# A change to a kernel

A Trainium2 kernel in raw Bass. Each change is traced through the code before it is run; then its result is given, and at the end why.

## The inputs

The reference program's inputs, by name, type and shape:

~~~text
x: float32 [8, 256, 288]
cond_1152: float32 [8, 288]
L0_cond_qkv_w: float32 [288, 864]
L0_cond_qkv_b: float32 [864]
L0_cond_proj_w: float32 [288, 288]
L0_cond_proj_b: float32 [288]
L0_cond_fc1_w: float32 [288, 1152]
L0_cond_fc1_b: float32 [1152]
L0_cond_fc2_w: float32 [1152, 288]
L0_cond_fc2_b: float32 [288]
L0_cond_ada_w: float32 [288, 1728]
L0_cond_ada_b: float32 [1728]
L1_cond_g1: float32 [1]
L1_cond_g2: float32 [1]
L1_cond_qkv_w: float32 [864, 288]
L1_cond_qkv_b: float32 [864]
L1_cond_qg: float32 [1]
L1_cond_kg: float32 [1]
L1_cond_proj_w: float32 [288, 288]
L1_cond_proj_b: float32 [288]
L1_cond_fc1_w: float32 [1152, 288]
L1_cond_fc1_b: float32 [1152]
L1_cond_fc2_w: float32 [288, 1152]
L1_cond_fc2_b: float32 [288]
L1_cond_ada_w: float32 [1728, 288]
L1_cond_ada_b: float32 [1728]
~~~

## The kernel

This version passes the check below. Parts that the changes do not touch are left out, as marked.

~~~python
from contextlib import ExitStack
import numpy as np
import concourse.bass as bass
from concourse import mybir
F32 = mybir.dt.float32
F32R = mybir.dt.float32r
U32 = mybir.dt.uint32
I32 = mybir.dt.int32
ALU = mybir.AluOpType
ACT = mybir.ActivationFunctionType
AX = mybir.AxisListType
P = 128
NB = 8
NU = 2 * NB
TOK = 256
NT = TOK // P
D = 288
H = 16
DH = D // H
# ... lines 20 to 22 left out
GH, NG = 4, 4
# ... lines 24 to 28 left out
BLK = BH * DH
QKW = 2 * D
KDATA = 3 * DH
KMAX = KDATA + 8
KSUM = KMAX + 1
# ... lines 34 to 42 left out
M0, M1, S0, S1, V0, V1, W0, W1 = range(8)
PASSES = ((0, 0, P), (1, 1, P), (0, 3, P), (1, 4, P), (3, 0, P), (4, 1, P), (2, 2, KREM))
COL_BLOCKS = ((0, BLK), (BLK, 2 * BLK), (2 * BLK, 3 * BLK), (3 * BLK, 4 * BLK), (4 * BLK, QKW))
def wait(eng, sem, value):
    if value > 0:
        eng.wait_ge(sem, value)
def is_unit(u):
    return 0 <= u < NU
def layer_of(u):
    return u // NB
# ... lines 53 to 63 left out
    rows = [(3, 0, 0, 0, 4, 0, DH), (3, 72, 1, 0, 3, 0, DH), (3, 126, 1, 3, 1, 0, 2),
            (4, 0, 1, 3, 1, 2, 16), (4, 16, 2, 0, 4, 0, DH), (4, 88, 3, 0, 2, 0, DH), (4, 124, 3, 2, 1, 0, 4)]
# ... lines 66 to 74 left out
def build(nc, A, out):
    with ExitStack() as ctx:
        sb = lambda name, shape, dt=F32: ctx.enter_context(nc.sbuf_tensor(name, shape, dt))
        sem = lambda name: ctx.enter_context(nc.semaphore(name))
# ... lines 79 to 107 left out
        stack = sb("stack", [P, 2, 2, H // 2 * TOK], F32R)
# ... lines 109 to 116 left out
        nm = sb("nm", [2 * H, TOK], F32R)
# ... lines 118 to 122 left out
        with ExitStack() as at:
            sw = lambda name, shape, dt=F32R: at.enter_context(nc.sbuf_tensor(name, shape, dt))
            wqkv = sw("wqkv", [P, 5, 3 * D])
            wproj = sw("wproj", [P, 5, D])
# ... lines 127 to 131 left out
        with ExitStack() as at:
            sw = lambda name, shape: at.enter_context(nc.sbuf_tensor(name, shape, F32))
# ... lines 134 to 137 left out
        with ExitStack() as at:
            sw = lambda name, shape: at.enter_context(nc.sbuf_tensor(name, shape, F32))
# ... lines 140 to 149 left out
        ps = ctx.enter_context(nc.psum_tensor("ps", [P, 8, 512], F32))
        x_mid = nc.dram_tensor("x_mid", (NB, TOK, D), F32, kind="Internal").ap()
# ... lines 152 to 162 left out
        wt_done, wr_done = sem("wt_done"), sem("wr_done")
        xp_in, xr_in = sem("xp_in"), [sem("xr_in0"), sem("xr_in1")]
        gate_a_in, gate_m_in = sem("gate_a_in"), sem("gate_m_in")
        stack_in, nm_in, v_in = ([sem(f"{s}{p}") for p in range(2)] for s in ("stack_in", "nm_in", "v_in"))
        v_out, stored = sem("v_out"), sem("stored")
        bn_done, aggr_done, var_done, rstd_done = (sem(s) for s in ("bn_done", "aggr_done", "var_done", "rstd_done"))
        z_done, zt_ps, y_done, hi_done, rem_done, lo_done = (
            sem(s) for s in ("z_done", "zt_ps", "y_done", "hi_done", "rem_done", "lo_done"))
        qk_ps, qkr_ps, qkh_done, qkl_done = (sem(s) for s in ("qk_ps", "qkr_ps", "qkh_done", "qkl_done"))
# ... lines 172 to 174 left out
        ordq_done, ordk_done, wide_done = sem("ordq_done"), sem("ordk_done"), sem("wide_done")
        mx_ps, mx_done, nt_ps, nm_done = (sem(s) for s in ("mx_ps", "mx_done", "nt_ps", "nm_done"))
        sc_ps, exp_done, av_ps, osb_done = (sem(s) for s in ("sc_ps", "exp_done", "av_ps", "osb_done"))
        ot_ps, rcp_done, orow_done, or_ps, ohi_done, olo_done = (
            sem(s) for s in ("ot_ps", "rcp_done", "orow_done", "or_ps", "ohi_done", "olo_done"))
        pj_ps, gated_done, x_att = (sem(s) for s in ("pj_ps", "gated_done", "x_att"))
        f1_ps, gelu_done, ghi_done, glo_done = (sem(s) for s in ("f1_ps", "gelu_done", "ghi_done", "glo_done"))
        f2_ps, f2g_done, x_mlp = (sem(s) for s in ("f2_ps", "f2g_done", "x_mlp"))
        def q_of(u, phase):
            return NORM_AT[("attention", "mlp")[phase], u]
# ... lines 185 to 190 left out
        def _(sp):
# ... lines 192 to 206 left out
            def load_wqkv(layer):
                for blk, slot in ((0, 3), (1, 4), (2, 2)):
                    to, w = wqkv_raw[:, slot, :], A[f"wqkv{layer}"][:, blk, :]
# ... lines 210 to 213 left out
            def load_wproj(layer):
                w = A[f"wproj{layer}"]
                heads = w.rearrange("(j e) g n -> g j e n", j=GH)
                for slot, row, g, j, nj, d, nd in PROJ_ROWS:
                    src = heads[g, j:j + nj, d:d + nd, :] if nj > 1 else heads[g, j, d:d + nd, :]
                    sp.dma_start(wproj_raw[row:row + nj * nd, slot, :], src).then_inc(wp_in, 16)
                for row in (3 * REM, 3 * REM + 1):
                    sp.dma_start(wproj_raw[row:row + 1, 2, :], w[DH:DH + 1, 0, :]).then_inc(wp_in, 16)
# ... lines 222 to 224 left out
            def load_xp(u):
                b = u % NB
                if u > 0:
                    sp.wait_ge(z_done, 4 * q_of(u - 1, 0) + 4)
                for half in range(NT):
                    if layer_of(u) == 0:
                        src = A["x"][b, P * half:P * half + P, :].rearrange("(j r) d -> r j d", r=H)
                    else:
                        sp.wait_ge(stored, 16 * (b + 1))
                        src = x_mid[b, P * half:P * half + P, :]
                    sp.dma_start(xp[:, half, :], src).then_inc(xp_in, 16)
            def load_xr(u):
# ... lines 237 to 239 left out
                src = A["x"] if layer_of(u) == 0 else x_mid
                sp.dma_start(xr[:, u % 2, :, :], src[b].rearrange("(t p) d -> p t d", p=P)).then_inc(xr_in[u % 2], 16)
            def load_gate_a(u):
                wait(sp, gated_done, 2 * u)
                sp.dma_start(gate_a[:, :], gates_dram[layer_of(u), u % NB, 0, :].partition_broadcast(P)).then_inc(gate_a_in, 16)
            def load_gate_m(u):
                wait(sp, f2g_done, 2 * u)
# ... lines 247 to 251 left out
            def store_gates(layer):
                sp.wait_ge(rows_set, 2 * layer + 2)
                wait(sp, tanh_done, layer)
                sp.dma_start(gates_dram[layer].rearrange("b g d -> b (g d)"), ada_rows[layer]).then_inc(gates_out, 16)
            def stack_rows(u, side):
                par = u % 2 if layer_of(u) == 1 else 0
                if u <= NB:
                    wait(sp, ordq_done, 2 * u)
                    wait(sp, ordk_done, 2 * u)
# ... lines 261 to 263 left out
                for half in range(2):
                    for part, tile in enumerate((qk_h, qk_h, qk_l) if side == 0 else (qk_h, qk_l, qk_h)):
                        if tile is qk_l:
                            sp.wait_ge(qkl_done, 3 * u + 1 + side)
                        rows = slice(64 * half + DH * part, 64 * half + DH * part + DH)
                        cols = tile[0:BLK, 2 * TOK * side:2 * TOK * (side + 1)]
                        if layer_of(u) == 0:
                            to = stack[rows, par, side, 0:14 * P].rearrange("d (h a t) -> d h a t", h=7, a=2)
                            src = cols.rearrange("r (a f t) -> r a f t", a=2, f=2)[:, :, half, :]
                        else:
                            to = stack[rows, par, side, 0:7 * TOK].rearrange("d (h t) -> d h t", h=7)
                            src = cols[:, half * TOK:(half + 1) * TOK]
                        sp.dma_start(to.bitcast(F32), src.bitcast(F32)).then_inc(stacked(u)[0], 16)
            def stack_tail(u):
                par = u % 2 if layer_of(u) == 1 else 0
                sp.wait_ge(qkh_done, 3 * u + 3)
                sp.wait_ge(qkl_done, 3 * u + 3)
                for side in range(2):
                    for half in range(2):
                        for part, tile in enumerate((qk_h, qk_h, qk_l) if side == 0 else (qk_h, qk_l, qk_h)):
                            rows = slice(64 * half + DH * part, 64 * half + DH * part + DH)
                            if layer_of(u) == 0:
                                to = stack[rows, par, side, 14 * P:16 * P].rearrange("d (h t) -> d h t", h=2)
                                src = tile[2 * DH * side:2 * DH * (side + 1), 4 * TOK + half * P:4 * TOK + (half + 1) * P]
                            else:
                                to = stack[rows, par, side, 7 * TOK:8 * TOK]
                                src = tile[2 * DH * side + half:2 * DH * (side + 1):2, 4 * TOK:5 * TOK]
                            sp.dma_start(to.bitcast(F32), src.bitcast(F32)).then_inc(stacked(u)[0], 16)
            def clear_pattern(u):
# ... lines 293 to 296 left out
                for half in range(2):
                    sp.dma_start(stack[64 * half + KDATA:64 * half + KMAX, u % 2, 1, :].rearrange("p (h t) -> p h t", t=P).bitcast(F32),
                                 apart_r[:, 2, :].unsqueeze(1).to_broadcast([8, H, P]).bitcast(F32)).then_inc(zero_in[u % 2], 16)
            def v_to_groups(u):
                par = u % 2
                sp.wait_ge(v_done, 2 * u + 2)
                wait(sp, v_in[par], 16 * (u // 2))
                for half in range(2):
                    sp.dma_start(v_dram[par].rearrange("(j f r) d -> f r j d", f=2, r=H)[half], v_row[:, half, :]).then_inc(v_out, 16)
                sp.wait_ge(v_out, 32 * u + 32)
                wait(sp, av_ps, 4 * (u - 1))
                sp.dma_start(v_sb[:, par, :, 0:DH],
                             v_dram[par].rearrange("(j g) (h d) -> h j g d", j=8, h=H)).then_inc(v_in[par], 16)
# ... lines 310 to 319 left out
            for half in range(2):
                for side in range(2):
                    sp.dma_start(stack[64 * half + KDATA:64 * half + KMAX, 0, side, :].rearrange("p (h t) -> p h t", t=P).bitcast(F32),
                                 apart_r[:, side, :].unsqueeze(1).to_broadcast([8, H, P]).bitcast(F32)).then_inc(fill_in, 16)
                sp.dma_start(stack[64 * half + KMAX:64 * half + KSUM, 0, 1, :].rearrange("p (h t) -> p h t", t=P).bitcast(F32),
                             ones_r[0:1, :].unsqueeze(1).to_broadcast([1, H, P]).bitcast(F32)).then_inc(fill_in, 16)
            def step(n):
# ... lines 327 to 333 left out
                if O == 7:
                    sp.wait_ge(pj_ps, 2 * NB)
# ... lines 336 to 377 left out
        def _(pool):
            def norm_scale(u, phase):
                q = q_of(u, phase)
                k = phase
# ... lines 382 to 393 left out
            def h_lo(u, phase):
                q = q_of(u, phase)
                pool.wait_ge(hi_done, q + 1)
                pool.tensor_tensor(hs[:, phase, 3:5, :], y[:, 0:2, :], hs[:, phase, 0:2, :].bitcast(F32),
                                   ALU.subtract).then_inc(lo_done, 1)
            def add_attention(u, t):
                pool.wait_ge(gated_done, 2 * u + t + 1)
# ... lines 401 to 410 left out
            def qk_norm(u, t):
                m = u - NB
                pool.wait_ge(rs_chain, 12 * m + 12)
                main = qk_row[:, t, 0:4 * BLK].rearrange("p (b d h) -> p b d h", b=4, d=DH)
                scale = rs[:, t, 0:28].rearrange("p (b h) -> p b h", b=4)
                pool.tensor_tensor(main, main, scale.unsqueeze(2).to_broadcast([P, 4, DH, 7]), ALU.mult)
                rest = qk_row[:, t, 4 * BLK:QKW].rearrange("p (s d i) -> p s d i", s=2, d=DH)
                scale = rs[:, t, 28:32].rearrange("p (s i) -> p s i", s=2)
                pool.tensor_tensor(rest, rest, scale.unsqueeze(2).to_broadcast([P, 2, DH, 2]), ALU.mult).then_inc(norm_done, 1)
# ... lines 420 to 424 left out
            def w2_low(layer, c):
                m = slice(3 * c, 3 * c + 3)
                pool.wait_ge(w2_hi, 3 * layer + c + 1)
                pool.tensor_tensor(w2[:, 1, m, :], w2_raw[:, 1, m, :], w2[:, 0, m, :].bitcast(F32), ALU.subtract).then_inc(w2_lo, 1)
            def step(n):
# ... lines 430 to 442 left out
                if R == 8:
                    blocks_low(wqkv_raw, wqkv, 1, wq_hi, wq_lo)
                if O == 7:
                    blocks_low(wproj_raw, wproj, 1, wp_hi, wp_lo)
                if O == 8:
                    blocks_low(w1_raw, w1, 1, w1_hi, w1_lo)
                if is_unit(G):
                    add_mlp(G, 1)
                if is_unit(O):
# ... lines 452 to 464 stand in the diff
                    blocks_low(w1_raw, w1, 0, w1_hi, w1_lo)
                if n == 0:
                    for c in range(3):
                        w2_low(0, c)
            pool.memset(floor[:, :], EPS0)
            pool.memset(neg_half[:, :], -0.5).then_inc(pool_set, 1)
            pool.wait_ge(pool_set, 1)
            pool.memset(stack[:, 0, :, :].rearrange("p a t -> p (a t)").bitcast(F32), 0.0)
            pool.memset(v_sb[:, :, :, DH + 1:32].rearrange("p a t e -> p (a t) e"), 0.0)
            pool.memset(v_sb[:, :, :, DH:DH + 1].rearrange("p a t e -> p (a t) e"), 1.0).then_inc(set_up, 1)
            blocks_low(wqkv_raw, wqkv, 0, wq_hi, wq_lo)
# ... lines 476 to 478 left out
        def _(act):
            def blocks_high(raw, w, layer, w_in, dmas, hi, tmp, width):
# ... lines 481 to 483 left out
                for c in range(0, width, QKW):
                    end = min(c + QKW, width)
                    wait(act, wr_done, tmp)
                    act.activation(sq[0:KREM, 0:end - c].bitcast(F32R), raw[0:KREM, 2, c:end], ACT.Copy).then_inc(wt_done, 1)
                    tmp += 1
            def w2_high(layer):
                act.wait_ge(w2_in, 48 * (layer + 1))
                for c in range(3):
                    m = slice(3 * c, 3 * c + 3)
                    act.activation(w2[:, 0, m, :], w2_raw[:, 1, m, :], ACT.Copy).then_inc(w2_hi, 1)
            def modulate(u, phase):
                q = q_of(u, phase)
                wait(act, rem_done, q)
                wait(act, lo_done, q)
                act.wait_ge(mod_set, (1 if phase == 0 else 2) if layer_of(u) == 0 else 3)
                for blk in range(3):
                    rows = P if blk < 2 else 3 * REM
                    act.wait_ge(zt_ps, 2 * q + (1 if blk < 2 else 2))
                    src = ps[0:rows, M0, blk * TOK:(blk + 1) * TOK] if blk < 2 else ps[0:rows, M1, 0:TOK]
                    b = u % NB
                    act.activation(y[0:rows, blk, :], src, ACT.Identity, bias=mod[0:rows, layer_of(u), 2 * phase, blk, b:b + 1],
                                   scale=mod[0:rows, layer_of(u), 2 * phase + 1, blk, b:b + 1]).then_inc(y_done, 1)
            def qk_high(u, part):
# ... lines 507 to 512 left out
                rows, cols = (BLK, 2 * TOK) if part < 2 else (4 * DH, TOK)
                bank = (S0, S1, S0)[part] if layer_of(u) == 0 else W1
                act.activation(qk_h[0:rows, 2 * TOK * part:2 * TOK * part + cols], ps[0:rows, bank, 0:cols], ACT.Copy,
                               scale=qk_gain[0:rows, layer_of(u), part:part + 1]).then_inc(qkh_done, 1)
            def row_out(u, i):
                m = u - NB
                act.wait_ge(qkr_ps, 4 * m + i + 1)
                if i == 0:
                    wait(act, ht_ps, 3 * m)
                    act.wait_ge(v_out, 32 * NB)
                act.activation(qk_row[:, i // 2, (i % 2) * D:(i % 2 + 1) * D], ps[:, (S0, S1)[i % 2], 0:D], ACT.Copy).then_inc(row_done, 1)
            def squares(u, t):
                m = u - NB
                act.wait_ge(row_done, 4 * m + 2 * t + 2)
                wait(act, ss_done, 2 * m + t)
                if t == 0 and u in (NB, NB + 2, NB + 3):
                    act.wait_ge(wr_done, {NB: 7, NB + 2: 8, NB + 3: 10}[u])
                act.activation(sq[:, :], qk_row[:, t, :], ACT.Square).then_inc(sq_done, 1)
            def values_out(u, t):
                act.wait_ge(v_ps, 2 * u + t + 1)
                if layer_of(u) == 0:
                    wait(act, v_out, 32 * u)
                    act.activation(v_row[:, t, :], ps[:, (V0, V1)[t], 0:D], ACT.Copy).then_inc(v_done, 1)
                else:
                    wait(act, av_ps, 4 * (u - 1))
                    act.activation(v_sb[:, u % 2, t * H:(t + 1) * H, 0:DH],
                                   ps[:, (V0, V1)[t], 0:D].rearrange("p (h d) -> p h d", h=H), ACT.Copy).then_inc(v_done, 1)
            def exps(u, e):
                i = n_half(u) + e
                act.wait_ge(sc_ps, i + 1)
                if layer_of(u) == 0:
                    wait(act, av_ps, 4 * (u - 1) + e // 2 + 1)
# ... lines 545 to 550 left out
                act.activation(prob[:, i % RING, :], ps[:, (S0, S1)[e % 2], :], ACT.Exp).then_inc(exp_done, 1)
            def o_copy(u, g):
                act.wait_ge(av_ps, 4 * u + g + 1)
                wait(act, ot_ps, 2 * u)
                act.activation(o_sb[:, g, :], ps[:, (V0, V1)[g % 2], (g // 2) * TOK:(g // 2 + 1) * TOK], ACT.Copy).then_inc(osb_done, 1)
            def o_high(u):
                act.wait_ge(or_ps, 2 * u + 1)
                wait(act, f1_ps, NM * u)
                act.activation(hs[:, 1, 0:2, :].rearrange("p a t -> p (a t)"), ps[:, M0, :], ACT.Copy).then_inc(ohi_done, 1)
                act.wait_ge(or_ps, 2 * u + 2)
                act.activation(hs[0:3 * REM, 1, 2, :], ps[0:3 * REM, M1, 0:TOK], ACT.Copy).then_inc(ohi_done, 1)
            def gelu(u, m):
                act.wait_ge(f1_ps, NM * u + m + 1)
                if m % 3 == 0:
                    wait(act, glo_done, 3 * u + m // 3 - 1)
                func = ACT.Gelu if layer_of(u) == 0 else ACT.Gelu_apprx_tanh
                act.activation(g_y[:, (u + m // 3) % 2, m % 3, :], ps[:, (W0, W1)[m % 2], 0:TOK], func).then_inc(gelu_done, 1)
            def g_high(u, j):
                act.wait_ge(gelu_done, NM * u + 3 * j + 3)
                wait(act, f2_ps, 2 * u)
# ... lines 571 to 588 stand in the diff
                    act.wait_ge(fill_in, 16 * 6)
                    wait(act, sc_ps, n_half(u))
                groups = slice(8 * part, 8 * part + 8)
                act.activation(stack[:, 1, 0, :].rearrange("p (r h j) -> p r h j", r=H, h=H)[:, groups, :, :],
                               stack[:, 0, 0, :].rearrange("p (h r j) -> p r h j", r=H, h=H)[:, groups, :, :].bitcast(F32),
                               ACT.Copy).then_inc(ordq_done, 1)
            def step(n):
# ... lines 596 to 631 left out
                if R == 8:
                    blocks_high(wqkv_raw, wqkv, 1, wq_in, WQ_DMAS, wq_hi, 5, 3 * D)
                if O == 7:
                    act.wait_ge(ss_done, 2 * (R - NB))
                    blocks_high(wproj_raw, wproj, 1, wp_in, WP_DMAS, wp_hi, 7, D)
# ... lines 637 to 653 left out
                for i in range(pieces):
# ... lines 655 to 660 left out
                        if i in (1, 3, 4):
                            qk_high(R, (1, 3, 4).index(i))
                        elif i >= 5:
                            values_out(R, i - 5)
                    else:
                        if i < 4:
# ... lines 667 to 674 stand in the diff
                if is_unit(O):
                    g_high(O, 2)
                if G == 7:
                    w2_high(1)
                if n == -2:
                    act.wait_ge(b2_chain, 2)
                    blocks_high(wproj_raw, wproj, 0, wp_in, WP_DMAS, wp_hi, 2, D)
# ... lines 682 to 689 left out
            blocks_high(wqkv_raw, wqkv, 0, wq_in, WQ_DMAS, wq_hi, 0, 3 * D)
# ... lines 691 to 693 left out
        def _(dve):
# ... lines 695 to 701 left out
            def conditions(layer, part):
                dve.wait_ge(ada_ps, 1 if (layer, part) == (0, 0) else 3 * layer + 3)
                for phase in ((0,) if layer == 0 and part == 0 else (1,) if layer == 0 else (0, 1)):
                    if layer == 1 and part == 1:
                        break
                    src = ps[:, W0, 6 * NB * phase:6 * NB * (phase + 1)].rearrange("p (k c b) -> p k c b", k=2, c=3)
                    shift, scale = mod[:, layer, 2 * phase, :, :], mod[:, layer, 2 * phase + 1, :, :]
                    dve.tensor_copy(shift[:, 0:2, :], src[:, 0, 0:2, :])
                    for r in range(3):
                        rows = slice(REM * r, REM * r + REM)
                        dve.tensor_copy(shift[rows, 2, :], src[0:REM, 0, 2, :])
                    for rows, of, blks in [(slice(0, P), slice(0, P), slice(0, 2))] + [
                            (slice(REM * r, REM * r + REM), slice(0, REM), slice(2, 3)) for r in range(3)]:
                        if layer == 0:
                            last = dve.tensor_scalar(scale[rows, blks, :], src[of, 1, blks, :], 1.0, None, ALU.add)
                        else:
                            last = dve.tensor_scalar(scale[rows, blks, :], src[of, 1, blks, :], 1.0, gains[of, phase:phase + 1],
# ... lines 719 to 721 left out
            def gate_rows(layer):
                dve.wait_ge(ada_ps, 3 * layer + 3)
                for i in range(2):
                    src = ps[0:NB, W0, 96:96 + D] if i == 0 else ps[0:NB, W1, 0:D]
                    dve.tensor_copy(ada_rows[layer][:, i * D:(i + 1) * D], src).then_inc(rows_set, 1)
            def stats(u, phase):
                q = q_of(u, phase)
                for t in range(NT):
                    if phase == 0:
                        if t == 0:
                            dve.wait_ge(xp_in, 32 * (u + 1))
                        src = xp[:, t, :]
                    else:
                        dve.wait_ge(x_att, 2 * u + t + 1)
                        src = xr[:, u % 2, t, :]
                    dve.bn_stats(bn[:, phase, t, :], src).then_inc(bn_done, 1)
                for t in range(NT):
                    dve.wait_ge(bn_done, 2 * q + t + 1)
                    dve.bn_aggr(mv[:, phase, t, :], bn[:, phase, t, :]).then_inc(aggr_done, 1)
            def normalize(u, phase):
                q = q_of(u, phase)
                dve.wait_ge(rstd_done, q + 1)
                wait(dve, zt_ps, 2 * q)
                for t in range(NT):
                    src = xp[:, t, :] if phase == 0 else xr[:, u % 2, t, :]
                    rest = z[:, t, 2 * P:ZW].rearrange("p (a r) -> p a r", a=3)
                    wide = src[:, 2 * P:D].unsqueeze(1).to_broadcast([P, 3, REM])
                    for to, x_in in ((z[:, t, 0:2 * P], src[:, 0:2 * P]), (rest, wide)):
                        if layer_of(u) == 0:
                            ins = dve.tensor_scalar(to, x_in, mv[:, phase, t, 0:1], rstd[:, phase, t:t + 1],
                                                    ALU.subtract, ALU.mult)
                        else:
                            ins = dve.tensor_scalar(to, x_in, rstd[:, phase, t:t + 1], None, ALU.mult)
                        ins.then_inc(z_done, 1)
            def h_hi(u, phase):
                q = q_of(u, phase)
                dve.wait_ge(y_done, 3 * q + 3)
                if phase == 0:
                    wait(dve, v_ps, 2 * u)
                else:
                    dve.wait_ge(pj_ps, 2 * u + 2)
                dve.tensor_copy(hs[:, phase, 0:3, :], y[:, :, :]).then_inc(hi_done, 1)
                dve.wait_ge(hi_done, q + 1)
                low = slice(2 * REM, 3 * REM)
                dve.tensor_tensor(hs[low, phase, 2, :], y[low, 2, :], hs[low, phase, 2, :].bitcast(F32),
                                  ALU.subtract).then_inc(rem_done, 1)
            def qk_low(u, part):
                dve.wait_ge(qkh_done, 3 * u + part + 1)
                rows, cols = (BLK, 2 * TOK) if part < 2 else (4 * DH, TOK)
                bank = (S0, S1, S0)[part] if layer_of(u) == 0 else W1
                at = slice(2 * TOK * part, 2 * TOK * part + cols)
                dve.scalar_tensor_tensor(out=qk_l[0:rows, at], in0=ps[0:rows, bank, 0:cols],
                                         scalar=qk_gain[0:rows, layer_of(u), part:part + 1], in1=qk_h[0:rows, at].bitcast(F32),
                                         op0=ALU.mult, op1=ALU.subtract).then_inc(qkl_done, 1)
            def head_sums(u, t):
                m = u - NB
                dve.wait_ge(sq_done, 2 * m + t + 1)
                if t == 0:
                    wait(dve, norm_done, 2 * m)
                dve.tensor_reduce(ss[:, t, 0:28].rearrange("p (b h) -> p b h", b=4),
                                  sq[:, 0:4 * BLK].rearrange("p (b d h) -> p b h d", b=4, d=DH), AX.X, ALU.add)
                dve.tensor_reduce(ss[:, t, 28:32].rearrange("p (s i) -> p s i", s=2),
                                  sq[:, 4 * BLK:QKW].rearrange("p (s d i) -> p s i d", s=2, d=DH),
                                  AX.X, ALU.add).then_inc(ss_done, 1)
# ... lines 786 to 803 left out
            def maxima(u, e):
                dve.wait_ge(mx_ps, n_half(u) + e + 1)
                if e == 0:
                    wait(dve, nt_ps, u)
                src = ps[:, (M0, M1)[e % 2], :]
                if layer_of(u) == 0:
                    at = H * (e % 2) + 4 * (e // 2)
                    dve.tensor_reduce(mx[:, at:at + 4], src.rearrange("p (c t) -> p c t", c=4), AX.X, ALU.max).then_inc(mx_done, 1)
                else:
                    at = 8 * (e % 2) + e // 2
                    dve.tensor_reduce(mx[:, at:NT * H:H], src.rearrange("p (a t) -> p a t", a=NT), AX.X, ALU.max).then_inc(mx_done, 1)
            def order_k(u, part):
                if part == 0:
                    dve.wait_ge(*stacked(u))
                    dve.wait_ge(fill_in, 16 * 6)
                    wait(dve, sc_ps, n_half(u))
                groups = slice(8 * part, 8 * part + 8)
                dve.tensor_copy(stack[:, 1, 1, :].rearrange("p (r h j) -> p r h j", r=H, h=H)[:, groups, :, :],
                                stack[:, 0, 1, :].rearrange("p (h r j) -> p r h j", r=H, h=H)[:, groups, :, :].bitcast(F32)
                                ).then_inc(ordk_done, 1)
            def o_normalize(u):
                for t in range(NT):
                    dve.wait_ge(ot_ps, 2 * u + t + 1)
                    o = ps[:, (V0, V1)[t], :].rearrange("p (h e) -> p h e", h=H)
                    dve.reciprocal(rcp[:, t, :], o[:, :, DH]).then_inc(rcp_done, 1)
                wait(dve, or_ps, 2 * u)
                for t in range(NT):
                    dve.wait_ge(rcp_done, 2 * u + t + 1)
                    o = ps[:, (V0, V1)[t], :].rearrange("p (h e) -> p h e", h=H)
                    dve.tensor_tensor(o_row[:, t, 0:D].rearrange("p (h d) -> p h d", h=H), o[:, :, 0:DH],
                                      rcp[:, t, :].unsqueeze(2).to_broadcast([P, H, DH]), ALU.mult).then_inc(orow_done, 1)
                dve.wait_ge(orow_done, 2 * u + 2)
                dve.tensor_copy(o_row[:, :, D:ZW].rearrange("p t (a r) -> p t a r", a=2),
                                o_row[:, :, 2 * P:D].unsqueeze(2).to_broadcast([P, NT, 2, REM])).then_inc(wide_done, 1)
            def o_low(u):
                dve.wait_ge(ohi_done, 2 * u + 1)
                dve.tensor_tensor(hs[:, 1, 3:5, :].rearrange("p a t -> p (a t)"), ps[:, M0, :],
                                  hs[:, 1, 0:2, :].rearrange("p a t -> p (a t)").bitcast(F32), ALU.subtract).then_inc(olo_done, 1)
                dve.wait_ge(ohi_done, 2 * u + 2)
                low = slice(2 * REM, 3 * REM)
                dve.tensor_tensor(hs[low, 1, 2, :], ps[low, M1, 0:TOK], hs[low, 1, 2, :].bitcast(F32),
                                  ALU.subtract).then_inc(olo_done, 1)
            def gated(u, t):
                dve.wait_ge(pj_ps, 2 * u + t + 1)
                if t == 0:
                    dve.wait_ge(gate_a_in, 16 * (u + 1))
                wait(dve, x_mlp, 2 * (u - 2) + t + 1 if u >= 2 else 0)
                dve.tensor_tensor(res[:, t, :], ps[:, (M0, M1)[t], 0:D], gate_a[:, :], ALU.mult).then_inc(gated_done, 1)
            def mlp_gated(u, t):
# ... lines 853 to 855 left out
                wait(dve, x_att, 2 * min(u + 1, NU - 1) + t + 1)
                dve.tensor_tensor(res[:, t, :], ps[:, (W0, W1)[t], 0:D], gate_m[:, :], ALU.mult).then_inc(f2g_done, 1)
            def step(n):
# ... lines 859 to 872 left out
                if is_unit(O):
                    gated(O, 0)
                if is_unit(R):
                    normalize(R, 0)
                if is_unit(O):
                    gated(O, 1)
# ... lines 879 to 904 stand in the diff
                        maxima(X, 2 * k + 1)
# ... lines 906 to 913 stand in the diff
                    conditions(0, 1)
                    gate_rows(0)
                if n == -1:
                    conditions(1, 0)
                    gate_rows(1)
# ... lines 919 to 926 left out
            for side in range(2):
                dve.tensor_copy(apart_r[:, side, :].rearrange("p (r j) -> p r j", j=TG),
                                apart[:, side, :].rearrange("p (j g) -> p g j", j=TG)[:, 0:H, :])
# ... lines 930 to 951 left out
            blocks_rest(wqkv_raw, wqkv, 0, 3 * D)
# ... lines 953 to 961 left out
        def _(pe):
            def condition(layer, part):
# ... lines 964 to 978 left out
                for phase in phases:
                    for kind in range(2 * phase, 2 * phase + 2):
                        for blk in range(3):
                            at = 6 * NB * phase + ((kind % 2) * 3 + blk) * NB
# ... lines 983 to 998 left out
            def transpose_z(u, phase):
                q = q_of(u, phase)
                pe.wait_ge(z_done, 4 * q + 4)
                wait(pe, y_done, 3 * q)
                for blk in range(2):
                    for t in range(NT):
                        ins = pe.transpose(ps[:, M0, blk * TOK + t * P:blk * TOK + (t + 1) * P],
                                           z[:, t, blk * P:(blk + 1) * P], ident[:, :])
                ins.then_inc(zt_ps, 1)
                for t in range(NT):
                    ins = pe.transpose(ps[0:3 * REM, M1, t * P:(t + 1) * P],
                                       z[:, t, 2 * P:ZW], ident[:, :])
                ins.then_inc(zt_ps, 1)
            def o_transpose(u):
                pe.wait_ge(osb_done, 4 * u + 4)
                pe.wait_ge(v_done, 2 * min(u + 3, NU))
                for t in range(NT):
                    for g in range(4):
                        ins = pe.transpose(ps[:, (V0, V1)[t], g * P:(g + 1) * P], o_sb[:, g, t * P:(t + 1) * P], ident[:, :])
# ... lines 1018 to 1046 stand in the diff
                to = ps[0:hi - lo, at[0], at[1]:at[1] + TOK]
# ... lines 1048 to 1053 stand in the diff
            def qk_rows(u, i):
# ... lines 1055 to 1061 stand in the diff
                else:
                    wait(pe, v_done, 2 * u)
                rows_product((V0, V1)[t], 0, t, wqkv, slice(2 * D, 3 * D)).then_inc(v_ps, 1)
            def heads_transpose(u, part):
                m = u - NB
                if part == 0:
# ... lines 1068 to 1077 left out
            def tile_group(half, side, r, rows):
                return stack[64 * half:64 * half + rows, 1, side, r * P:(r + 1) * P]
            def max_scores(u, k):
                par = u % 2
# ... lines 1082 to 1085 left out
                if k == 0:
                    if layer_of(u) == 1:
                        pe.wait_ge(*stacked(u))
                        if u < NB + 2:
                            pe.wait_ge(zero_in[par], 32)
                    if is_unit(u - 2):
                        pe.wait_ge(y_done, 3 * q_of(u - 2, 1) + 3)
                    elif is_unit(u + 1):
                        pe.wait_ge(y_done, 3 * q_of(u + 1, 0) + 3)
                else:
                    pe.wait_ge(mx_done, base + 2 * k)
                if layer_of(u) == 0:
                    for c in range(4):
                        for half in range(2):
                            ins = pe.matmul(ps[:, (M0, M1)[half], c * P:(c + 1) * P], tile_group(half, 0, 4 * k + c, KMAX),
                                            tile_group(half, 1, 4 * k + c, KMAX), start=True, stop=True)
                            if c == 3:
                                ins.then_inc(mx_ps, 1)
                else:
                    for t in range(NT):
                        for half in range(2):
                            rows = slice(64 * half, 64 * half + KMAX)
                            ins = pe.matmul(ps[:, (M0, M1)[half], t * TOK:(t + 1) * TOK],
                                            stack[rows, par, 0, k * TOK + t * P:k * TOK + (t + 1) * P],
                                            stack[rows, par, 1, k * TOK:(k + 1) * TOK], start=True, stop=True)
                            if t == 1:
                                ins.then_inc(mx_ps, 1)
            def transpose_max(u):
                pe.wait_ge(mx_done, n_half(u + 1))
                if layer_of(u) == 0:
                    pe.transpose(ps[0:2 * H, M0, 0:P], mx[:, :], ident[:, :]).then_inc(nt_ps, 1)
                else:
                    for t in range(NT):
                        ins = pe.transpose(ps[0:H, M0, t * P:(t + 1) * P], mx[:, t * H:(t + 1) * H], ident[:, :])
                    ins.then_inc(nt_ps, 1)
            def scores(u, k):
# ... lines 1122 to 1128 stand in the diff
                    else:
                        pe.wait_ge(row_done, 4 * (last - NB) + 4)
                        pe.wait_ge(qkl_done, 3 * NB)
                else:
                    pe.wait_ge(exp_done, base + 2 * k)
                if layer_of(u) == 0:
                    for c in range(4):
                        for half in range(2):
                            ins = pe.matmul(ps[:, (S0, S1)[half], c * P:(c + 1) * P], tile_group(half, 1, 4 * k + c, KSUM),
                                            tile_group(half, 0, 4 * k + c, KSUM), start=True, stop=True)
                            if c == 3:
                                ins.then_inc(sc_ps, 1)
                else:
                    for t in range(NT):
                        for half in range(2):
                            rows = slice(64 * half, 64 * half + KSUM)
                            ins = pe.matmul(ps[:, (S0, S1)[half], t * TOK:(t + 1) * TOK],
                                            stack[rows, par, 1, k * TOK + t * P:k * TOK + (t + 1) * P],
                                            stack[rows, par, 0, k * TOK:(k + 1) * TOK], start=True, stop=True)
                            if t == 1:
                                ins.then_inc(sc_ps, 1)
            def prob_v(u, g):
                par = u % 2
                base = n_half(u)
                bank, at = (V0, V1)[g % 2], (g // 2) * TOK
                if g == 0:
                    if is_unit(u - 1):
                        pe.wait_ge(orow_done, 2 * u)
                    if layer_of(u) == 0:
                        pe.wait_ge(v_in[par], 16 * (u // 2 + 1))
# ... lines 1159 to 1161 left out
                if layer_of(u) == 0:
                    pe.wait_ge(exp_done, base + 2 * g + 2)
                    for half in range(2):
                        for c in range(4):
                            to = ps[32 * c:32 * c + 32, bank, at:at + TOK].rearrange("p (h f j) -> p f h j", f=2, j=8)[:, half, :, :]
                            ins = pe.matmul(to, v_sb[:, par, H * half + 4 * g + c, :],
                                            prob[:, (base + 2 * g + half) % RING, c * P:(c + 1) * P], start=True, stop=True)
                else:
                    pe.wait_ge(exp_done, base + 4 * g + 4)
                    for t in range(NT):
                        for j in range(4):
                            h = 4 * g + j
                            ins = pe.matmul(ps[32 * j:32 * j + 32, bank, at:at + TOK], v_sb[:, par, t * H + h, :],
                                            prob[:, (base + h) % RING, t * TOK:(t + 1) * TOK], start=(t == 0), stop=(t == NT - 1))
# ... lines 1176 to 1183 stand in the diff
                        pe.wait_ge(wr_done, 5 if u == 0 else 10)
                elif m == 1:
                    wait(pe, f2g_done, 2 * u)
# ... lines 1187 to 1192 stand in the diff
            def fc2(u, t, part):
                if part == 0:
                    pe.wait_ge(gelu_done, NM * (u + 1))
                    if t == 1 and is_unit(u + 3) and layer_of(u + 3) == 1:
                        pe.wait_ge(qkl_done, 3 * (u + 3) + 3)
                    if t == 0 and u % NB == 0:
# ... lines 1199 to 1209 left out
            def step(n):
# ... lines 1211 to 1245 left out
                if is_unit(R):
                    if is_unit(O):
                        pe.wait_ge(gated_done, 2 * O + 2)
                    elif is_unit(S):
                        pe.wait_ge(nm_done, S + 1)
                    transpose_z(R, 0)
                chunk(4)
                down(4)
                chunk(5)
# ... lines 1255 to 1265 stand in the diff
                    prob_v(S, 2)
                if is_unit(S):
                    prob_v(S, 3)
                front = n_front(R)
# ... lines 1270 to 1277 stand in the diff
                    if is_unit(S):
                        pe.wait_ge(exp_done, n_half(S + 1))
                    elif R > 0:
                        pe.wait_ge(qkl_done, 3 * R)
                for i in range(pieces):
                    if i >= front:
# ... lines 1284 to 1308 left out
def kernel(**inputs):
# ... lines 1310 to 1319 left out
    order = [h * DH + d for blk in (range(0, 2 * BH, 2), range(1, 2 * BH, 2), range(2 * BH, H)) for d in range(DH) for h in blk]
    cols = np.array(order + [D + o for o in order] + list(range(2 * D, 3 * D)))
# ... lines 1322 to 1325 left out
    for layer in range(2):
        g = lambda name: a[f"L{layer}_cond_{name}"]
        turn = (lambda w: w) if layer == 0 else (lambda w: w.T)
        wqkv = blocks(turn(g("qkv_w"))[:, cols])
        wqkv[3 * REM:KREM, 2] = g("qkv_b")[cols]
        w1 = blocks(turn(g("fc1_w")))
        w1[3 * REM:KREM, 2] = g("fc1_b")
        wproj = np.zeros((P, NG, D), f32)
        pw = turn(g("proj_w")).reshape(NG, GH, DH, D)
        for j in range(GH):
            wproj[32 * j:32 * j + DH] = pw[:, j].transpose(1, 0, 2)
        wproj[DH, 0] = g("proj_b")
        ins[f"wqkv{layer}"], ins[f"w1{layer}"], ins[f"wproj{layer}"] = wqkv, w1, wproj
# ... lines 1339 to 1350 left out
    ins["apart"] = np.ascontiguousarray(np.broadcast_to(
        np.stack([own.astype(f32), np.where(own, 0.0, -BIG).astype(f32)], axis=1), (TG, 2, TOK)))
    ins["ident"] = np.eye(P, dtype=f32)
    rows = np.arange(P)
# ... lines 1355 to 1360 left out
    A = {k: nc.dram_tensor(f"in_{k}", v.shape, F32, kind="ExternalInput").ap() for k, v in ins.items()}
# ... lines 1362 to 1365 left out
~~~

## The check

Each version is built for the chip and then run in the instruction-level simulator with its race detector on. The run must end, and the outputs must be finite and agree with the reference within bounds. A version can fail by a data race, a semaphore race, a deadlock, NaN or inf, wrong values, a read of memory that it has not written, or a refusal by the build. The simulator fills memory that was never written with NaN and refuses most reads of bytes that still belong to an earlier tile.

## Change 1, to the kernel above

~~~diff
--- before.py
+++ after.py
@@ -452,13 +452,14 @@
                     h_lo(O, 1)
                 if is_unit(O):
                     g_low(O, 0)
+                if is_unit(R) and layer_of(R) == 1:
+                    qk_norm(R, 0)
+                    qk_norm(R, 1)
+                if is_unit(O):
                     g_low(O, 1)
                 if G == 7:
                     for c in range(3):
                         w2_low(1, c)
-                if is_unit(R) and layer_of(R) == 1:
-                    qk_norm(R, 0)
-                    qk_norm(R, 1)
                 if n == -2:
                     blocks_low(wproj_raw, wproj, 0, wp_hi, wp_lo)
                 if n == -1:
@@ -571,18 +572,19 @@
                 act.activation(g_hi[:, 3 * j:3 * j + 3, :], g_y[:, (u + j) % 2, :, :], ACT.Copy).then_inc(ghi_done, 1)
             def negate_max(u):
                 act.wait_ge(nt_ps, u + 1)
-                wait(act, nm_in[(u - 1) % 2], 32 * ((u - 1) // 2 + 1) if u > 0 else 0)
+                wait(act, nm_in[(u - 1) % 2], 16 * ((u - 1) // 2 + 1) if u > 0 else 0)
                 rows, cols = (2 * H, P) if layer_of(u) == 0 else (H, TOK)
                 act.activation(nm[0:rows, 0:cols], ps[0:rows, M0, 0:cols], ACT.Copy, scale=-1.0).then_inc(nm_done, 1)
             def max_rows(u):
                 par = u % 2
                 act.wait_ge(nm_done, u + 1)
-                for half in range(2):
-                    if layer_of(u) == 0:
-                        row, src = stack[64 * half + KMAX:64 * half + KSUM, 1, 0, :], nm[H * half:H * half + H, 0:P]
-                    else:
-                        row, src = stack[64 * half + KMAX:64 * half + KSUM, par, 0, :], nm[8 * half:8 * half + 8, :]
-                    act.dma_start(row.bitcast(F32), src.bitcast(F32)).then_inc(nm_in[par], 16)
+                if layer_of(u) == 0:
+                    rows = stack[KMAX:KMAX + 65:64, 1, 0, :].rearrange("p (g t) -> p g t", t=P)
+                    src = nm[0:2 * H, 0:P]
+                else:
+                    rows = stack[KMAX:KMAX + 65:64, par, 0, :].rearrange("p (g t) -> p g t", t=TOK)
+                    src = nm[0:H, :]
+                act.dma_start(rows.bitcast(F32), src.bitcast(F32)).then_inc(nm_in[par], 16)
             def order_q(u, part):
                 if part == 0:
                     act.wait_ge(*stacked(u))
@@ -667,8 +669,8 @@
                             row_out(R, i)
                         else:
                             values_out(R, i - 4)
-                        if i in (2, 4):
-                            squares(R, i // 2 - 1)
+                        if i in (2, 5):
+                            squares(R, i // 3)
                     if i == turn:
                         negate_max(X)
                         max_rows(X)
@@ -879,26 +881,30 @@
                     stats(O, 1)
                 if is_unit(G):
                     mlp_gated(G, 0)
+                if is_unit(O):
+                    normalize(O, 1)
                 if is_unit(R):
                     h_hi(R, 0)
-                if is_unit(O):
-                    normalize(O, 1)
                 if R == 8:
                     blocks_rest(wqkv_raw, wqkv, 5, 3 * D)
                 if O == 7:
                     blocks_rest(wproj_raw, wproj, 7, D)
                 if O == 8:
                     blocks_rest(w1_raw, w1, 8, F)
+                if is_unit(X) and layer_of(X) == 0:
+                    order_k(X, 0)
                 if is_unit(G):
                     mlp_gated(G, 1)
                 if is_unit(O):
                     h_hi(O, 1)
                 if is_unit(X) and layer_of(X) == 0:
-                    order_k(X, 0)
                     order_k(X, 1)
-                if is_unit(X) and layer_of(X) == 1:
-                    for e in range(16):
-                        maxima(X, e)
+                for k in range(8):
+                    if is_unit(X) and layer_of(X) == 1:
+                        maxima(X, 2 * k)
+                        maxima(X, 2 * k + 1)
+                    if is_unit(R) and layer_of(R) == 1 and k in (2, 6):
+                        head_sums(R, k // 4)
                 for k in range(4):
                     if is_unit(X) and layer_of(X) == 0:
                         maxima(X, 2 * k)
@@ -906,8 +912,6 @@
                     if is_unit(R) and layer_of(R) == 0 and k < 3:
                         qk_low(R, k)
                 if is_unit(R) and layer_of(R) == 1:
-                    head_sums(R, 0)
-                    head_sums(R, 1)
                     rsqrt_heads(R)
                 if n == -2:
                     blocks_rest(wproj_raw, wproj, 2, D)
@@ -1018,29 +1022,36 @@
                     ins.then_inc(ot_ps, 1)
             def o_transpose_back(u):
                 pe.wait_ge(orow_done, 2 * u + 2)
-                pe.wait_ge(wide_done, u + 1)
                 pe.wait_ge(nm_done, min(u + 2, NU))
                 for blk in range(2):
                     for t in range(NT):
                         ins = pe.transpose(ps[:, M0, blk * TOK + t * P:blk * TOK + (t + 1) * P],
                                            o_row[:, t, blk * P:(blk + 1) * P], ident[:, :])
                 ins.then_inc(or_ps, 1)
+                pe.wait_ge(wide_done, u + 1)
                 for t in range(NT):
                     ins = pe.transpose(ps[0:3 * REM, M1, t * P:(t + 1) * P],
                                        o_row[:, t, 2 * P:ZW], ident[:, :])
                 ins.then_inc(or_ps, 1)
-            def rows_product(bank, k, t, w, cols):
+            def h_low_ready(u, phase):
+                pe.wait_ge(lo_done, q_of(u, phase) + 1)
+                pe.wait_ge(rem_done, q_of(u, phase) + 1)
+            def rows_product(bank, k, t, w, cols, low_ready=None):
                 for n, (a, b, rows) in enumerate(PASSES):
+                    if n == 4 and low_ready is not None:
+                        low_ready()
                     ins = pe.matmul(ps[:, bank, 0:D], hs[0:rows, k, a, t * P:(t + 1) * P], w[0:rows, b, cols],
                                     start=(n == 0), stop=(n == len(PASSES) - 1))
                 return ins
             def project(u, t):
+                def low_ready():
+                    pe.wait_ge(olo_done, 2 * u + 2)
                 if t == 0:
-                    pe.wait_ge(olo_done, 2 * u + 2)
+                    pe.wait_ge(ohi_done, 2 * u + 2)
                     if u % NB == 0:
                         pe.wait_ge(wp_lo, 2 * (layer_of(u) + 1))
                         pe.wait_ge(wr_done, 3 if u == 0 else 8)
-                rows_product((M0, M1)[t], 1, t, wproj, slice(0, D)).then_inc(pj_ps, 1)
+                rows_product((M0, M1)[t], 1, t, wproj, slice(0, D), low_ready if t == 0 else None).then_inc(pj_ps, 1)
             def qk_block(u, i):
                 lo, hi = COL_BLOCKS[i]
                 at = (S0, 0) if i in (0, 4) else (S0, TOK) if i == 1 else (S1, 0) if i == 2 else (S1, TOK)
@@ -1048,6 +1059,8 @@
                 if i == 4:
                     pe.wait_ge(qkl_done, 3 * u + 1)
                 for n, (a, b, rows) in enumerate(PASSES):
+                    if i == 0 and n == 4:
+                        h_low_ready(u, 0)
                     ins = pe.matmul(to, wqkv[0:rows, b, lo:hi], hs[0:rows, 0, a, :], start=(n == 0), stop=(n == len(PASSES) - 1))
                 if i in (1, 3, 4):
                     ins.then_inc(qk_ps, 1)
@@ -1055,7 +1068,8 @@
                 m = u - NB
                 if i >= 2:
                     pe.wait_ge(row_done, 4 * m + i - 1)
-                rows_product((S0, S1)[i % 2], 0, i // 2, wqkv, slice((i % 2) * D, (i % 2 + 1) * D)).then_inc(qkr_ps, 1)
+                rows_product((S0, S1)[i % 2], 0, i // 2, wqkv, slice((i % 2) * D, (i % 2 + 1) * D),
+                             (lambda: h_low_ready(u, 0)) if i == 0 else None).then_inc(qkr_ps, 1)
             def values(u, t):
                 if is_unit(u - 2):
                     pe.wait_ge(osb_done, 4 * (u - 2) + t + 3)
@@ -1122,7 +1136,7 @@
                 par = u % 2
                 base = n_half(u)
                 if k == 0:
-                    pe.wait_ge(nm_in[par], 32 * (u // 2 + 1))
+                    pe.wait_ge(nm_in[par], 16 * (u // 2 + 1))
                     last = min(u + 1, NU - 1)
                     if layer_of(last) == 0:
                         pe.wait_ge(qkl_done, 3 * last + 3)
@@ -1176,8 +1190,7 @@
                 ins.then_inc(av_ps, 1)
             def fc1(u, m):
                 if m == 0:
-                    pe.wait_ge(rem_done, q_of(u, 1) + 1)
-                    pe.wait_ge(lo_done, q_of(u, 1) + 1)
+                    pe.wait_ge(hi_done, q_of(u, 1) + 1)
                     wait(pe, f2g_done, 2 * u - 1)
                     if u % NB == 0:
                         pe.wait_ge(w1_lo, 2 * (layer_of(u) + 1))
@@ -1187,6 +1200,8 @@
                 else:
                     pe.wait_ge(gelu_done, NM * u + m - 1)
                 for n, (a, b, rows) in enumerate(PASSES):
+                    if m == 0 and n == 4:
+                        h_low_ready(u, 1)
                     ins = pe.matmul(ps[:, (W0, W1)[m % 2], 0:TOK], w1[0:rows, b, m * P:(m + 1) * P], hs[0:rows, 1, a, :],
                                     start=(n == 0), stop=(n == len(PASSES) - 1))
                 ins.then_inc(f1_ps, 1)
@@ -1255,11 +1270,11 @@
                 down(5)
                 if is_unit(S):
                     prob_v(S, 1)
+                if is_unit(O):
+                    pe.wait_ge(gated_done, 2 * O + 2)
+                    transpose_z(O, 1)
                 chunk(6)
                 down(6)
-                if is_unit(O):
-                    pe.wait_ge(gated_done, 2 * O + 2)
-                    transpose_z(O, 1)
                 chunk(7)
                 down(7)
                 if is_unit(S):
@@ -1270,8 +1285,7 @@
                 pieces = front + (NM if is_unit(O) else 0)
                 chunks, turn = max_after(X, front) if is_unit(X) else ((), -1)
                 if is_unit(R):
-                    pe.wait_ge(rem_done, q_of(R, 0) + 1)
-                    pe.wait_ge(lo_done, q_of(R, 0) + 1)
+                    pe.wait_ge(hi_done, q_of(R, 0) + 1)
                     if R % NB == 0:
                         pe.wait_ge(wq_lo, 2 * (layer_of(R) + 1))
                         pe.wait_ge(wr_done, 2 if R == 0 else 7)
~~~

### Trace

1. The hunks in order.
 - Pool step: `qk_norm(R, 0)` and `qk_norm(R, 1)` move between `g_low(O, 0)` and `g_low(O, 1)`.
 - Activation `negate_max` and `max_rows`: two row DMAs become one into partitions `KMAX:KMAX + 65:64` of `stack`; the `nm_in` count goes from 32 to 16 per unit.
 - Activation step: `squares(R, 1)` moves from i = 4 to i = 5.
 - Vector step: `normalize(O, 1)` goes before `h_hi(R, 0)`; `order_k(X, 0)` moves up; `head_sums` goes among the layer-1 `maxima`.
 - PE `o_transpose_back`: the `wide_done` wait moves behind the M0 transposes.
 - PE `rows_product` and `project`: the start wait becomes `ohi_done`, with `olo_done` awaited at n = 4, for t = 0.
 - PE `qk_block`, `qk_rows`, `fc1` and step: the start wait becomes `hi_done`, with `lo_done` and `rem_done` awaited at n = 4.
 - PE `scores`: `nm_in` count 16. PE step: `transpose_z(O, 1)` goes before `chunk(6)`.

2. Row DMA shapes. KDATA = 3 * 18 = 54, KMAX = 62, KSUM = 63. `KMAX:KMAX + 65:64` is 62:127:64, partitions 62 and 126, which are the old rows 64 * half + 62. Each row of a slice `stack[:, par, side, :]` has 8 * 256 = 2048 elements.
 - Layer 0: the destination is [2, 16, 128] and the source is nm[0:32, 0:128], 4096 elements each. Row 62 takes nm 0 to 15 and row 126 takes nm 16 to 31, as H * half gave before.
 - Layer 1: the destination is [2, 8, 256] and the source is nm[0:16, :], split 8 and 8 as before.
 The partition step is in dim 0 and the later dims stay in the row, which is the form the Trainium skill's DMA page asks for. Both access patterns visit their elements in the same order.

3. Do the `nm_in` counts agree? Unit 0 raises nm_in[0] to 16, and `scores(0, 0)` waits 16 * (0 // 2 + 1) = 16. Unit 9 is the fifth unit on nm_in[1], giving 80; `scores` waits 16 * (4 + 1) = 80. `negate_max(10)` waits nm_in[1] at 16 * (9 // 2 + 1) = 80. Unit 15 gives 128, and 16 * (7 + 1) = 128. Every printed wait matches. One DMA is in flight per increment, so only its full 16 meets the wait.

4. `o_transpose_back`. The M0 transposes read `o_row[:, t, 0:256]`, written by the multiply that raises `orow_done`; `orow_done >= 2 * u + 2` stays in front. The copy that raises `wide_done` writes only columns D:ZW. Those are read by the M1 transposes, now directly behind `pe.wait_ge(wide_done, u + 1)`. Closed there.

5. `qk_block`, `qk_rows` and `fc1`. PASSES has a = 0, 1, 0, 1, 3, 4, 2. Passes 0 to 3 read hs blocks 0 and 1, written by the copy under `hi_done`. Blocks 3 and 4 come from `h_lo` (`lo_done`), and block 2 is amended under `rem_done`; their first reads are at n = 4, 5 and 6, behind `h_low_ready`. Does an early start write a bank that the low parts still read? `h_hi` and `h_lo` take `y` and `hs`, both in SBUF, while the products go to S0, S1, W0 or W1. No PSUM input is involved, so the later wait is enough here.

6. `project` takes the same treatment, but its low part differs. The hs reads first: passes 0 to 3 read blocks 0 and 1, written by the first `o_high` activation; block 2's Copy is the second; `ohi_done >= 2 * u + 2` covers both. Blocks 3, 4 and the amended 2 sit behind `olo_done >= 2 * u + 2` at n = 4. SBUF is in order.

7. Now the bank that `project` writes. `rows_product((M0, M1)[t], 1, t, ...)` with t = 0 writes `ps[:, M0, 0:D]`, starting with n = 0, `start=True`. Who still reads M0? `o_low(u)` has `dve.tensor_tensor(hs[:, 1, 3:5, :]..., ps[:, M0, :], hs[:, 1, 0:2, :]..., ALU.subtract).then_inc(olo_done, 1)`. That subtraction needs the transposed output still standing in M0.
 Trip u = 0: PE transposes into M0 and M1, or_ps = 2. `o_high(0)` copies M0 and raises ohi_done to 1, which releases `o_low`'s first subtraction on the Vector engine. Activation copies M1 and raises ohi_done to 2, which releases both PE and `o_low`'s second subtraction. Nothing says that the first subtraction has completed when ohi_done is 2: its completion is told by olo_done = 1. PE may issue matmul n = 0 into M0 at that point.

8. Could some other wait order them?
 - At u = 0, `wp_lo` and `wr_done >= 3` concern weights, not the subtraction.
 - At u = 1 the `u % NB == 0` branch is skipped, so `ohi_done >= 4` is the only wait inside `project(1, 0)` before n = 0.
 - The printed Vector increments that follow `o_low`, such as `gated_done`, follow from `pj_ps`, which `project` itself raises; PE cannot have waited on them earlier for the same u.
 - The `olo_done` wait at n = 4 is behind four matmuls that have already overwritten columns 0 to 287 of M0.
 - The call order in PE step lines 1211 to 1245 is left out; no printed wait there or in `project` carries the subtraction's completion.
 Before the change, `olo_done >= 2 * u + 2` at the start held back this write. The new wait removes that edge.

9. The same for M1: `o_low`'s second subtraction reads `ps[low, M1, 0:TOK]`, and M1 is written by `project(u, 1)`, issued after t = 0's n = 4 wait on `olo_done >= 2 * u + 2`. M1 is safe; only M0 is exposed. The overlap also covers the same bank and quadrants with a PE write and a Vector read, which the Trainium skill's PSUM page names as a collision.

10. Remaining moves.
 - `normalize(O, 1)` before `h_hi(R, 0)`: normalize waits `rstd_done` and `zt_ps`, not R's `hi_done`; no cycle is seen.
 - `order_k(X, 0)` earlier: its own waits on `stacked(u)`, `fill_in` and `sc_ps` go with it.
 - `head_sums(R, 0)` behind maxima k = 2 and `head_sums(R, 1)` behind k = 6: `max_scores` chunk 7 needs 14 maxima, all issued before the second. The chunk positions and `turn` are from `max_after`, which is left out, so a cycle through `negate_max` cannot be judged.
 - `transpose_z(O, 1)` before `chunk(6)` needs `z_done`, behind `mlp_gated(G, 0)`; the part count of `down` is left out.
 - `qk_norm` ahead of `g_low(O, 1)`: `gelu` at m = 6 needs glo_done 3 * u + 1, from `g_low(O, 0)`, still ahead of it.

11. Weighing. The missing edge on M0 exists at u = 0 and does not rest on an unseen count. The possible cycles of step 10 depend on left-out lines and have no printed support. The forecast is that the race detector reports PE's `project(u, 0)` writing M0 against the Vector engine's `o_low(u)` read of M0, at the first unit reached.

Verdict before the run: it fails with a data race (chance of passing: 6 in 100).

### Result

The version failed with a data race.

~~~text
PsumBankConflict: PSUM bank conflict (core 0): PE WRITE(ps) and the earlier DVE READ(ps) both use PSUM bank 0, partitions 0-31, and nothing orders them: the earlier instruction is DVE instruction #130 and engine PE is only synchronized with DVE instructions through #129.
Prior Instruction I-3897 : DVE TensorTensor wait:S[ohi_done]>=1 out=[dt.float32r@hs_set+2048:[[2560, 128], [1, 512]]] in=[dt.float32@ps_set:[[4096, 128], [1, 512]], dt.float32@hs_set+1280:[[2560, 128], [1, 512]]] op=AluOpType.subtract  update:S[olo_done]++1
Current Instruction I-6106 :  PE Matmult wait:S[wr_done]>=3 out=[dt.float32@ps_set:[[4096, 128], [1, 288]]] in=[dt.float32r@wproj_set:[[1440, 128], [1, 288]], dt.float32r@hs_set+1280:[[2560, 128], [1, 128]]] start_tensor_calc=True stop_tensor_calc=False tile_size=(128, 128) tile_position=(0, 0) 
~~~

## Trying a fix

Step 7 found it: I-6106 is matmul n = 0 of `project(0, 0)`, and DVE #130, I-3897, is the first subtraction of `o_low(0)`. PE must await that subtraction's `olo_done` count, 2 * u + 1, before writing M0; the low blocks can still wait at n = 4.

~~~diff
--- before.py
+++ after.py
@@ -1049,4 +1049,5 @@
                 if t == 0:
                     pe.wait_ge(ohi_done, 2 * u + 2)
+                    pe.wait_ge(olo_done, 2 * u + 1)
                     if u % NB == 0:
                         pe.wait_ge(wp_lo, 2 * (layer_of(u) + 1))
~~~

The count 2 * u + 1 is reached by the first subtraction, so its M0 read ends before n = 0. The second increment follows on the same engine and needs only `ohi_done`, so no cycle arises. M1 stays behind count 2 * u + 2. The remaining risk is a fault hidden by this one: the moved `squares`, `head_sums` and `transpose_z` depend on left-out chunk positions. The printed waits show none, so passing is likelier. Chance of passing: 84 in 100.

The patched version deadlocked.

~~~text
DeadlockException: Deadlock detected!
simulate(): machine quiescent with 56 timeline(s) still parked — deadlock:
  core 0 I-1168: parked on SemWait { wait: SyncWait { sync_type: semaphore, id: 191, ant_name: Some("ghi_done"), wait_mode: sem_ge_imm, wait_value: Some(16), wait_reg: None }, receive_overhead_ns: 35 }
  core 0 I-1170: parked on DeviceAcquire { device: Engine { engine: Pool, component: WAIT_STAGE }, role: OTHER, parts: DeviceParts { mask: 65535, mode: 0 } }
  core 0 I-1171: parked on DeviceAcquire { device: Engine { engine: Pool, component: WAIT_STAGE }, role: OTHER, parts: DeviceParts { mask: 65535, mode: 0 } }
  core 0 I-1173: parked on DeviceAcquire { device: Engine { engine: Pool, component: WAIT_STAGE }, role: OTHER, parts: DeviceParts { mask: 65535, mode: 0 } }
[cut]
~~~

### A second try, on top of the first

The bank fault is gone; a deadlock it hid now shows. I-1168 wants `ghi_done` at 16: g_high raises it three times per unit, so 16 is g_high(5, 0). The printed offsets (u + 3 and u + 1) suggest the step with O = 5, X = 7, R = 8. There X is layer 0 and R layer 1, so the eight-turn Vector loop issues no maxima, yet issues `head_sums(8, 0)` and `head_sums(8, 1)`, ahead of every `maxima(7, e)`. They need `squares(8, 1)`, now at i = 5. PE's `max_scores(7, 1)` needs `maxima(7, 1)`, and Activation's `negate_max(7)` needs all eight; the first, likely placed before the needed piece, closes the cycle and keeps Activation from g_high(5, 0). The moved `head_sums` set it off. The layer-0 maxima must come first; swapping the loops does that and keeps the interleaving for layer-1 X.

~~~diff
--- before.py
+++ after.py
@@ -900,4 +900,10 @@
                 if is_unit(X) and layer_of(X) == 0:
                     order_k(X, 1)
+                for k in range(4):
+                    if is_unit(X) and layer_of(X) == 0:
+                        maxima(X, 2 * k)
+                        maxima(X, 2 * k + 1)
+                    if is_unit(R) and layer_of(R) == 0 and k < 3:
+                        qk_low(R, k)
                 for k in range(8):
                     if is_unit(X) and layer_of(X) == 1:
@@ -906,10 +912,4 @@
                     if is_unit(R) and layer_of(R) == 1 and k in (2, 6):
                         head_sums(R, k // 4)
-                for k in range(4):
-                    if is_unit(X) and layer_of(X) == 0:
-                        maxima(X, 2 * k)
-                        maxima(X, 2 * k + 1)
-                    if is_unit(R) and layer_of(R) == 0 and k < 3:
-                        qk_low(R, k)
                 if is_unit(R) and layer_of(R) == 1:
                     rsqrt_heads(R)
~~~

At X = 7, R = 8 the Vector engine again runs all eight maxima before either head sum, as in the passing kernel. In every other step only one loop has work, so no other order changes and no count moves. The risk is in later steps: `head_sums(R, 1)` stands before maxima 14 and 15, which is safe only if the left-out `turn` is at least 5. Spreading eight chunks makes that likely. Chance of passing: 83 in 100.

The patched version passed the check.

The run confirms both repairs together: the restored M0 edge, and the layer-0 maxima ahead of the head sums. It was not run on a chip. The patch cures both faults and keeps the layer-1 interleaving; the loop swap was not tried alone. "They need `squares(8, 1)`" holds for `head_sums(8, 1)`; `head_sums(8, 0)` needs `squares(8, 0)`. The step offsets and the place of the pieces were guessed at left-out lines.

## Why change 1 failed

The part of a bank that another engine reads may be overwritten only after that read is known to have completed, by its own increment or by one ordered after it; a copy of another bank by a third engine tells nothing of it. The full `olo_done` wait at the head of `project` gave that edge before the change. On a chip, the PSUM page's collision rule applies, and an earlier overwrite would also give wrong low parts.

The second fault is one of issue order. The Vector engine's queue is in order, so a parked head sum holds back every later maximum. On the trip where R enters layer 1 while X is still in layer 0, the placement by `k` in the layer-1 loop meant nothing. Before the change both head sums stood behind all maxima there.

The trace in hindsight. The forecast was right on the first fault. Step 7 decided it, and step 9 holds: M1 is covered by the `olo_done` wait at n = 4 of t = 0. Step 8 rested partly on the left-out PE step lines; the first message closes that doubt.

Step 10 is false for one trip. With R in layer 1 and X in layer 0, the `for k in range(8)` loop issues no maxima, so both `head_sums` calls stand ahead of all of X's maxima, not behind k = 2 and k = 6. Step 11 and the first try found no printed support for a cycle, yet the two printed loops show that order. With the M0 edge restored the version deadlocked, and with the loops swapped the patched version passed. Where exactly the cycle closed rests on left-out lines.

To carry over. When a wait is split so that a matmul group starts on its first operands, check what the old wait also held back: here the old `olo_done` wait kept the group's output bank from being overwritten while another engine still read it. When work moves into a loop guarded for one layer, trace the trip on which two units are in different layers.
